# A change to a kernel

A Trainium2 kernel in Tile for eight cores. Each change is traced through the code before it is run; then its result is given, and at the end why.

## The inputs

From the reference program:

~~~python
kernel_name = 'mk_audio_tower_d1_tok_audfeat256_r4_3b5fea'
~~~

The reference program's inputs, by name, type and shape, before any split over the cores:

~~~text
x: bfloat16 [4, 750, 128]
L0_tok_kernel: bfloat16 [3, 128, 64]
L0_tok_bias: bfloat16 [64]
L0_tok_beta: bfloat16 [64]
L0_tok_moving_mean: bfloat16 [64]
L0_tok_moving_var: bfloat16 [64]
L0_attn_Wqkv: bfloat16 [64, 1536]
L0_attn_bqkv: bfloat16 [1536]
L0_attn_W0: bfloat16 [512, 64]
L0_attn_b0: bfloat16 [64]
L0_ffn_w1s: bfloat16 [255, 64]
L0_ffn_b1s: bfloat16 [255]
L0_ffn_w2s: bfloat16 [255, 64, 64]
L0_ffn_b2s: bfloat16 [255, 64]
~~~

## The kernel

This version passes the check below.

~~~python
import numpy as np
import ml_dtypes
import concourse.bass as bass
from concourse import mybir
F32 = mybir.dt.float32
BF16 = mybir.dt.bfloat16
F16 = mybir.dt.float16
ALU = mybir.AluOpType
ACTF = mybir.ActivationFunctionType
AX = mybir.AxisListType
HALF = 374
KT = 125
TT = 126
H = 8
D = 64
def input_shard_spec():
    return {}
def _consts():
    a = np.zeros((128, 256), np.float32)
    for col in range(256):
        j = col if col < 127 else col - 1
        if col == 127:
            a[127, col] = -1.0
            continue
        rights = 0
        while j > 0:
            parent = (j - 1) // 2
            right = j == 2 * parent + 2
            a[parent, col] = 1.0 if right else -1.0
            rights += int(right)
            j = parent
        a[127, col] = -float(rights)
    sel = np.zeros((128, 4, 8), np.float32)
    for two in range(2):
        for p in range(4):
            sel[64 * two:64 * two + 64, p, 2 * p + two] = 1.0
    return np.concatenate([np.eye(128, dtype=np.float32), a, sel.reshape(128, 32)], 1).astype(ml_dtypes.bfloat16)
def kernel(tc, ins, outs):
    nc = tc.nc
    V, S, G, T, SP = nc.vector, nc.scalar, nc.gpsimd, nc.tensor, nc.sync
    out = outs[0]
    const_d = nc.inline_tensor(_consts(), name="const_c")
    x = ins["x"][:, :, :].rearrange("b n c -> (b n) c")
    def two_blocks(name, width):
        ap = ins[name][:]
        return bass.AP(ap.tensor, ap.offset, [[width, 128], [127 * width, 2], [1, width]])
    def sv(v, lo, hi):
        return v.with_bounds(min_val=lo, max_val=hi)
    with (
        tc.sbuf_pool(name="w", bufs=1) as W,
        tc.sbuf_pool(name="work", bufs=2) as K,
        tc.psum_pool(name="small", bufs=2) as PS,
    ):
        big = tc.psum_pool(name="big", bufs=3)
        PB = big.__enter__()
        const = W.tile([128, 416], BF16, name="const")
        ident = const[:, 0:128]
        tree = const[:, 128:384]
        xq = W.tile([128, 2, 128], BF16, name="xq")
        xk = W.tile([128, 128], BF16, name="xk")
        xv = W.tile([128, 128], BF16, name="xv")
        xo = W.tile([128, 384], BF16, name="xo")
        kern = W.tile([128, 3, D], BF16, name="kern")
        wq = W.tile([65, 1536], BF16, name="wq")
        bn = W.tile([128, 4, D], BF16, name="bn")
        b0 = W.tile([128, D], BF16, name="b0")
        w0 = W.tile([128, 4, 2, D], BF16, name="w0")
        w1 = W.tile([128, 2, 65], BF16, name="w1")
        w2 = W.tile([128, 2, 4096], BF16, name="w2")
        b2 = W.tile([128, 2, D], BF16, name="b2")
        ET = mybir.EngineType
        eps = W.tile([128, 3], F32, name="eps")
        V.memset(eps[:, 0:1], 1e-3)
        V.memset(eps[:, 1:2], 1e-5)
        V.memset(eps[:, 2:3], float(np.log(4.0)))
        V.memset(xo[96:128, 128:384], 0.0)
        def offsets(pid):
            b, c7 = pid // 2, pid // 7
            q_off = sv(2 - b % 3, 0, 2)
            k_off = sv(2 - (pid * 2 + 1) % 3, 0, 2)
            v_off = sv(4 - (pid * 2 + 2) % 3 - c7 * 3, 0, 4)
            return q_off, k_off, v_off
        inv4 = W.tile([128, D], F32, name="inv4")
        with tc.manual_schedule(engines={ET.Activation}):
            S.dma_start(out=bn[:, 0, :], in_=ins["L0_tok_moving_var"][None, :].to_broadcast([128, D]))
            S.dma_start(out=const[:], in_=const_d[:, :])
            S.dma_start(out=kern[:], in_=ins["L0_tok_kernel"].rearrange("k c o -> c k o"))
            S.preload_act_table_set("natural_log_exp_and_others")
            offs_s = offsets(S.partition_id())
            S.activation(inv4[:], bn[:, 0, :], ACTF.Ln, bias=eps[:, 0:1])
            S.activation(inv4[:], inv4[:], ACTF.Exp, bias=eps[:, 2:3], scale=-0.5)
        with tc.manual_schedule(engines={ET.Pool}):
            for i, n in ((1, "L0_tok_bias"), (2, "L0_tok_moving_mean"), (3, "L0_tok_beta")):
                G.dma_start(out=bn[:, i, :], in_=ins[n][None, :].to_broadcast([128, D]))
            G.dma_start(out=wq[:64, :], in_=ins["L0_attn_Wqkv"][:, :])
            G.dma_start(out=wq[64:65, :], in_=ins["L0_attn_bqkv"][None, :])
            gpid = G.partition_id()
            d_off = sv((gpid % 2) * HALF + 2, 2, 376)
        offs_v = offsets(V.partition_id())
        with tc.manual_schedule(engines={ET.SP}):
            pid = SP.partition_id()
            b = pid // 2
            row_q = sv(b * 249 + (b // 3) * 3, 0, 750)
            row_k = sv((pid * HALF + 2992) // 3 + (pid // 4) * 2 + 2, 999, 1874)
            row_v = sv((pid * HALF + 5984) // 3 + ((pid + 6) // 8) * 2 + 4 - pid // 7, 1998, 2872)
            row_o = sv(pid * HALF + b * 2, 0, 2624)
            SP.dma_start(out=xq[:126, :, :], in_=x[bass.ds(row_q, 252), :].rearrange("(g p) c -> p g c", p=126))
            SP.dma_start(out=xk[:, :], in_=x[bass.ds(row_k, 128), :])
            SP.dma_start(out=xv[:, :], in_=x[bass.ds(row_v, 128), :])
            SP.dma_start(out=xo[0:125, :], in_=x[bass.ds(row_o, 375), :].rearrange("(p c) n -> p (c n)", c=3))
            SP.dma_start(out=xo[125:126, 0:128], in_=x[bass.ds(row_o + 375, 1), :])
            w0v = ins["L0_attn_W0"].rearrange("(d p two) o -> two d p o", p=4, two=2)
            for two in range(2):
                SP.dma_start(out=w0[64 * two:64 * two + 64, :, two, :], in_=w0v[two])
            SP.dma_start(out=b0[:], in_=ins["L0_attn_b0"][None, :].to_broadcast([128, D]))
            SP.dma_start(out=w1[:, :, 0:64], in_=two_blocks("L0_ffn_w1s", 64))
            SP.dma_start(out=w1[:, :, 64:65], in_=two_blocks("L0_ffn_b1s", 1))
            SP.dma_start(out=b2[:], in_=two_blocks("L0_ffn_b2s", 64))
            w2f = ins["L0_ffn_w2s"].rearrange("n d o -> n (d o)")
            for part in range(2):
                for blk in range(2):
                    SP.dma_start(out=w2[:, blk, 2048 * part:2048 * part + 2048], in_=w2f[127 * blk:127 * blk + 128, 2048 * part:2048 * part + 2048])
        shift = W.tile([128, D], F32, name="shift")
        ks = W.tile([128, 3, D], BF16, name="ks")
        ksi = W.tile([128, 3, D], F16, name="ksi")
        V.tensor_scalar(ks[:], kern[:], 0.0, 0.5, ALU.is_ge, ALU.subtract)
        V.tensor_tensor(ksi[:], ks[:], inv4[:, None, :].to_broadcast([128, 3, D]), ALU.mult)
        V.tensor_tensor(shift[:], bn[:, 1, :], bn[:, 2, :], ALU.subtract)
        V.tensor_tensor(shift[:], shift[:], inv4[:], ALU.mult)
        V.scalar_tensor_tensor(shift[:], shift[:], 0.25, bn[:, 3, :], ALU.mult, ALU.add)
        shift16 = W.tile([1, D], F16, name="shift16")
        V.tensor_copy(shift16[:], shift[0:1, :])
        lnT = W.tile([65, 4, 128], F16, name="lnT")
        ones = W.tile([1, 128], F16, name="ones")
        V.memset(ones[:], 1.0)
        V.memset(lnT[64:65, :, :], 1.0)
        ident16 = W.tile([128, 128], F16, name="ident16")
        V.tensor_copy(ident16[:], ident)
        wr = [W.tile([65, 512], BF16, name=f"wr{c}") for c in range(3)]
        for c in range(3):
            dst = wr[c][:].rearrange("j (h d) -> j d h", h=8)
            src = wq[:, c * 512:c * 512 + 512].rearrange("j (d h) -> j d h", h=8)
            if c == 2:
                G.tensor_copy(dst, src)
            else:
                S.copy(dst, src)
        xsA = W.tile([128, 512], BF16, name="xsA")
        V.memset(xsA[:, 252:256], 0.5)
        ln = [W.tile([128, D], F16, name=f"ln{i}") for i in range(4)]
        st = W.tile([128, 4, 6], F32, name="st")
        mv = W.tile([128, 4, 2], F32, name="mv")
        rs = W.tile([128, 4], F32, name="rs")
        nmr = W.tile([128, 4], F32, name="nmr")
        def tokens(srcs, col, groups, cvs, pool, tag):
            tp = pool.tile([128, 256], BF16, name="tp", tag=tag)
            at = 0
            for s in srcs:
                n = s.shape[0]
                T.transpose(tp[:, at:at + n], s, ident[:n, :n])
                at += n
            V.tensor_scalar(xsA[:, col:col + at], tp[:, 0:at], 0.0, 0.5, ALU.is_ge, ALU.subtract)
            for i, first in groups:
                for k in range(3):
                    T.matmul(cvs[:TT, i, :], lhsT=xsA[:, first + k:first + k + TT], rhs=ksi[:, k, :], start=k == 0, stop=False)
                T.matmul(cvs[:TT, i, :], lhsT=ones[:, :TT], rhs=shift16[:], start=False, stop=True)
        def normalize(lo, hi, cvs):
            for i in range(lo, hi):
                V.bn_stats(st[:TT, i, :], cvs[:TT, i, :])
            for i in range(lo, hi):
                V.bn_aggr(mv[:TT, i, :], st[:TT, i, :])
            S.activation(rs[:TT, lo:hi], mv[:TT, lo:hi, 1], ACTF.Ln, bias=eps[:TT, 1:2])
            S.activation(rs[:TT, lo:hi], rs[:TT, lo:hi], ACTF.Exp, scale=-0.5)
            V.scalar_tensor_tensor(nmr[:TT, lo:hi], mv[:TT, lo:hi, 0], -1.0, rs[:TT, lo:hi], ALU.mult, ALU.mult)
            for i in range(lo, hi):
                if i % 2 == 0:
                    V.tensor_scalar(ln[i][:TT, :], cvs[:TT, i, :], mv[:TT, i, 0:1], rs[:TT, i:i + 1], ALU.subtract, ALU.mult)
                else:
                    S.activation(ln[i][:TT, :], cvs[:TT, i, :], ACTF.Identity, bias=nmr[:TT, i:i + 1], scale=rs[:TT, i:i + 1])
            lp = PS.tile([64, 4, 128], F16, name="lp", tag="s")
            for i in range(lo, hi):
                T.transpose(lp[:, i, :TT], ln[i][:TT, :], ident16[:TT, :TT])
            V.tensor_copy(lnT[:64, lo:hi, :TT], lp[:, lo:hi, :TT])
        cv = PB.tile([128, 4, D], F32, name="cv", tag="b")
        tokens([xq[:126, 0, :], xq[:126, 1, :]], 0, ((0, 0), (1, 125)), cv, PS, "s")
        tokens([xk[:, :]], 256, ((2, 256),), cv, PS, "s")
        normalize(0, 3, cv)
        z2T = [W.tile([65, n, 128], F16, name=f"z2T{n}") for n in (2, 1)]
        for t in z2T:
            G.memset(t[:, :, :], 1.0)
        qT = W.tile([128, 4, 768], F16, name="qT")
        kT = W.tile([128, 4, 392], F16, name="kT")
        vT = W.tile([128, 4, 384], F16, name="vT")
        G.memset(qT[:, :, 744:768], 0.0)
        G.memset(vT[:, :, 372:384], 0.0)
        G.memset(kT[:, :, 376:392], 0.0)
        G.memset(w0[0:64, :, 1, :], 0.0)
        G.memset(w0[64:128, :, 0, :], 0.0)
        mhalf = W.tile([128, 1], F32, name="mhalf")
        G.memset(mhalf[:], -0.5)
        sel = W.tile([128, 4, 8], F16, name="sel")
        G.tensor_copy(sel[:], const[:, 384:416].rearrange("q (p h) -> q p h", p=4))
        shift_b0 = W.tile([128, D], F32, name="shift_b0")
        G.tensor_tensor(shift_b0[:], shift[:], b0[:], ALU.add)
        xsO = W.tile([128, 3, TT], BF16, name="xsO")
        def interleaved(t, p, off, n):
            return t[:, p, bass.ds(off, 3 * n)].rearrange("p (t c) -> p c t", c=3)
        def project(dst, c, p, rhs):
            T.matmul(dst, lhsT=wr[c][:, 128 * p:128 * p + 128], rhs=rhs, start=True, stop=True)
        def q_ab(p, qp):
            V.tensor_scalar(interleaved(qT, p, offs_v[0], 250)[:, 0:2, :], qp, 0.125, None, ALU.mult)
        def q_c(p, qp):
            S.mul(interleaved(qT, p, offs_s[0], 250)[:, 2, :], qp, 0.125)
        def q_all(p, qp):
            V.tensor_scalar(interleaved(qT, p, offs_v[0], 250), qp, 0.125, None, ALU.mult)
        def qk_proj(p):
            qa = PS.tile([128, 2, 250], F32, name="qa", tag="s")
            kp = PS.tile([128, 3, TT], F32, name="kp", tag="s")
            for c in range(2):
                project(qa[:, c, :], c, p, lnT[:, 0:2, :125])
            for c in range(3):
                project(kp[:, c, :], c, p, lnT[:, 2, :TT])
            yield
            q_ab(p, qa[:])
            S.copy(interleaved(kT, p, offs_s[1], TT), kp[:])
            qc = PS.tile([128, 250], F32, name="qc", tag="s")
            project(qc[:], 2, p, lnT[:, 0:2, :125])
            yield
            q_c(p, qc[:])
        def v_tokens():
            tp = PS.tile([128, 128], BF16, name="tpv", tag="s")
            T.transpose(tp[:], xv[:, :], ident)
            yield
            V.tensor_scalar(xsA[:, 384:512], tp[:], 0.0, 0.5, ALU.is_ge, ALU.subtract)
            cvv = PS.tile([128, D], F32, name="cvv", tag="s")
            for k in range(3):
                T.matmul(cvv[:TT, :], lhsT=xsA[:, 384 + k:384 + k + TT], rhs=ksi[:, k, :], start=k == 0, stop=False)
            T.matmul(cvv[:TT, :], lhsT=ones[:, :TT], rhs=shift16[:], start=False, stop=True)
            yield
            V.bn_stats(st[:TT, 3, :], cvv[:TT, :])
            yield
            V.bn_aggr(mv[:TT, 3, :], st[:TT, 3, :])
            S.activation(rs[:TT, 3:4], mv[:TT, 3, 1:2], ACTF.Ln, bias=eps[:TT, 1:2])
            S.activation(rs[:TT, 3:4], rs[:TT, 3:4], ACTF.Exp, scale=-0.5)
            yield
            V.tensor_scalar(ln[3][:TT, :], cvv[:TT, :], mv[:TT, 3, 0:1], rs[:TT, 3:4], ALU.subtract, ALU.mult)
            lpv = PS.tile([64, 128], F16, name="lpv", tag="s")
            T.transpose(lpv[:, :TT], ln[3][:TT, :], ident16[:TT, :TT])
            yield
            V.tensor_copy(lnT[:64, 3, :TT], lpv[:, :TT])
        def v_proj(p):
            vp = PS.tile([128, 3, TT], F32, name="vp", tag="s")
            for c in range(3):
                project(vp[:, c, :], c, p, lnT[:, 3, :TT])
            yield
            if p % 2 == 0:
                V.tensor_copy(interleaved(vT, p, offs_v[2], TT), vp[:])
            else:
                S.copy(interleaved(vT, p, offs_s[2], TT), vp[:])
        hb = W.tile([128, 3, D], F32, name="hb")
        def own_tokens():
            op = PS.tile([128, 3, 128], BF16, name="op", tag="s")
            for c in range(3):
                T.transpose(op[:, c, :TT], xo[:TT, 128 * c:128 * c + 128], ident[:TT, :TT])
            yield
            V.tensor_scalar(xsO[:], op[:, :, :TT], 0.0, 0.5, ALU.is_ge, ALU.subtract)
            oc = PS.tile([128, 3, D], F32, name="oc", tag="s")
            for c in range(3):
                for k in range(3):
                    m, cc = (c + k) // 3, (c + k) % 3
                    T.matmul(oc[:KT, c, :], lhsT=xsO[:, cc, m:m + KT], rhs=ks[:, k, :], start=k == 0, stop=k == 2)
            yield
            V.tensor_tensor(hb[:KT], oc[:KT], inv4[:KT, None, :].to_broadcast([KT, 3, D]), ALU.mult)
            G.tensor_tensor(hb[:KT], hb[:KT], shift_b0[:KT, None, :].to_broadcast([KT, 3, D]), ALU.add)
        w1T = W.tile([65, 2, 128], BF16, name="w1T")
        def tree_weights():
            wp = PS.tile([65, 2, 128], BF16, name="wp", tag="s")
            for blk in range(2):
                T.transpose(wp[:, blk, :], w1[:, blk, :], ident)
            yield
            S.copy(w1T[:], wp[:])
            G.memset(w1T[:64, 0, 127:128], 0.0)
            G.memset(w1T[64:65, 0, 127:128], 1.0)
        Gt = W.tile([128, 3, H, D], F16, name="Gt")
        nm = W.tile([128, 3, H], F32, name="nm")
        sm = W.tile([128, 3, H], F32, name="sm")
        dg = W.tile([128, 3, H], F32, name="dg")
        def g_tile(c):
            gp = PS.tile([128, 512], F32, name="gp", tag="s")
            for p in range(4):
                T.matmul(gp[:KT, 128 * p:128 * p + 128], lhsT=vT[:, p, 4 + c:4 + c + 373:3], rhs=w0[:, p, :, :].rearrange("q t o -> q (t o)"), start=True, stop=True)
            yield
            (S.copy if c == 1 else V.tensor_copy)(Gt[:KT, c].rearrange("p h o -> p (h o)"), gp[:KT, :])
        def diag_products(prods):
            for c in range(3):
                prods[c] = K.tile([128, 4, 128], F16, name="prod", bufs=3)
                qd = qT[:, :, bass.ds(d_off + c, 375)].rearrange("p h (t c) -> p h t c", c=3)[:, :, :, 0]
                G.tensor_tensor(prods[c][:, :, :KT], kT[:, :, 2 + c:2 + c + 373:3], qd, ALU.mult)
            yield
        def diag(prods):
            dq = PS.tile([128, 3, H], F32, name="dq", tag="s")
            for c in range(3):
                for p in range(4):
                    T.matmul(dq[:KT, c, :], lhsT=prods[c][:, p, :KT], rhs=sel[:, p, :], start=p == 0, stop=p == 3)
            yield
            V.tensor_copy(dg[:KT], dq[:KT])
        sps = {}
        def scores(u):
            c, h = divmod(u, H)
            p, p0 = h // 2, 64 * (h % 2)
            sp = sps[u] = PB.tile([128, 2, 512], F32, name="sp", tag="b")
            for s in range(2):
                T.matmul(sp[:, s, :374], lhsT=kT[p0:p0 + 64, p, 2 + c:2 + c + 382:3], rhs=qT[p0:p0 + 64, p, 2 + 374 * s:376 + 374 * s], start=True, stop=True)
        def softmax(u):
            c, h = divmod(u, H)
            sp = sps.pop(u)
            V.tensor_reduce(nm[:KT, c, h:h + 1], sp[:KT, :, :374], axis=AX.XY, op=ALU.max, negate=True)
            junk = K.tile([128, 2, 374], BF16, name="junk")
            S.activation(junk[:KT], sp[:KT, :, :374], ACTF.Exp, bias=nm[:KT, c, h:h + 1], accum_out=sm[:KT, c, h:h + 1])
        ew = W.tile([128, 3, H], F32, name="ew")
        rw = W.tile([128, 3, H], F32, name="rw")
        aw = W.tile([128, 3, H], F32, name="aw")
        gm = W.tile([128, 3, H, D], F16, name="gm")
        h2 = W.tile([128, 3, D], F32, name="h2")
        z2 = W.tile([128, 3, D], F16, name="z2")
        st2 = W.tile([128, 3, 6], F32, name="st2")
        mv2 = W.tile([128, 3, 2], F32, name="mv2")
        rs2 = W.tile([128, 3], F32, name="rs2")
        hps = {}
        def weigh_1(c, lo, hi):
            V.tensor_tensor(ew[:KT, c, lo:hi], dg[:KT, c, lo:hi], nm[:KT, c, lo:hi], ALU.add)
            V.reciprocal(rw[:KT, c, lo:hi], sm[:KT, c, lo:hi])
            S.activation(ew[:KT, c, lo:hi], ew[:KT, c, lo:hi], ACTF.Exp)
        def weigh_2(c, lo, hi, eng):
            V.tensor_tensor(aw[:KT, c, lo:hi], ew[:KT, c, lo:hi], rw[:KT, c, lo:hi], ALU.mult)
            eng.tensor_tensor(gm[:KT, c, lo:hi, :], Gt[:KT, c, lo:hi, :], aw[:KT, c, lo:hi, None].to_broadcast([KT, hi - lo, D]), ALU.mult)
        def mix(c, lo, hi):
            if lo == 0:
                hps[c] = PS.tile([128, D], F32, name="hp", tag="s")
            for h in range(lo, hi):
                T.matmul(hps[c][:], lhsT=ident16[:KT, :], rhs=gm[:KT, c, h, :], start=h == 0, stop=h == H - 1)
        def add_h(c):
            V.tensor_tensor(h2[:KT, c, :], hps.pop(c)[:KT, :], hb[:KT, c, :], ALU.add)
        def norm_stats(cs):
            for c in cs:
                V.bn_stats(st2[:KT, c, :], h2[:KT, c, :])
            for c in cs:
                V.bn_aggr(mv2[:KT, c, :], st2[:KT, c, :])
            lo, hi = cs[0], cs[-1] + 1
            G.tensor_scalar(rs2[:KT, lo:hi], mv2[:KT, lo:hi, 1], 1e-5, None, ALU.add)
            G.tensor_tensor(rs2[:KT, lo:hi], rs2[:KT, lo:hi], mhalf[:KT, 0:1].to_broadcast([KT, hi - lo]), ALU.pow)
        def norm_apply(cs):
            for c in cs:
                V.tensor_scalar(z2[:KT, c, :], h2[:KT, c, :], mv2[:KT, c, 0:1], rs2[:KT, c:c + 1], ALU.subtract, ALU.mult)
            zp = PS.tile([64, 2, 128], F16, name="zp", tag="s")
            for i, c in enumerate(cs):
                T.transpose(zp[:, i, :KT], z2[:KT, c, :], ident16[:KT, :KT])
            return zp
        class Paths:
            def __init__(self, n):
                self.n = n
                self.zT = z2T[0] if n == 2 else z2T[1]
                self.al = W.tile([128, 2, n, 128], F32, name=f"al{n}")
                self.g = W.tile([128, n, 128], BF16, name=f"g{n}")
                self.pw = W.tile([128, 2, n, 128], BF16, name=f"pw{n}")
            def copy(self, zp):
                V.tensor_copy(self.zT[:64, :, :KT], zp[:, 0:self.n, :KT])
            def logits(self):
                self.lg = PS.tile([128, 2, self.n, 128], F32, name="lg", tag="s")
                for blk in range(2):
                    T.matmul(self.lg[:, blk], lhsT=w1T[:, blk, :], rhs=self.zT[:], start=True, stop=True)
            def turns(self):
                V.tensor_scalar(self.g[:], self.lg[:, 0], 0.0, None, ALU.is_gt)
                S.activation(self.al[:], self.lg[:], ACTF.Abs)
            def tree(self):
                self.cp = PS.tile([128, 2, self.n, 128], F32, name="cp", tag="s")
                for blk in range(2):
                    T.matmul(self.cp[:, blk], lhsT=tree[:, 128 * blk:128 * blk + 128], rhs=self.g[:], start=True, stop=True)
            def gelu(self, i):
                S.activation(self.al[:, :, i], self.al[:, :, i], ACTF.Gelu)
            def weights(self, i):
                V.scalar_tensor_tensor(self.pw[:, :, i], self.cp[:, :, i], -0.5, self.al[:, :, i], ALU.is_ge, ALU.mult)
        pws, accs, wes, sums = {}, {}, {}, {}
        def leaf_weights(c, q):
            pw = pws[c]
            wes[c, q] = [PW.tile([128, 512], F32, name="we", tag="we") for _ in range(2)]
            for s in (1, 0):
                for blk in range(2):
                    T.matmul(wes[c, q][s][:], lhsT=pw[:, blk, :], rhs=w2[:, blk, 1024 * q + 512 * s:1024 * q + 512 * s + 512], start=blk == 0, stop=blk == 1)
        def leaf_scale(c, q):
            we = wes.pop((c, q))
            zzs = []
            for s in (1, 0):
                zz = K.tile([128, 8, D], BF16, name=f"zz{s}", bufs=4)
                src = we[s][:KT, :].rearrange("p (d o) -> p d o", d=8)
                d0 = 16 * q + 8 * s
                xb = z2[:KT, c, d0:d0 + 8, None].to_broadcast([KT, 8, D])
                if s == 1:
                    ev = K.tile([128, 8, D], BF16, name="ev", bufs=3)
                    S.copy(ev[:KT], src)
                    G.tensor_tensor(zz[:KT], ev[:KT], xb, ALU.mult)
                else:
                    V.tensor_tensor(zz[:KT], src, xb, ALU.mult)
                zzs.insert(0, zz)
            sums[c, q] = zzs
        def leaf_add(c, q):
            if (c, q) == (2, 3):
                sums[c, q] = [sums.pop((c, 2))] + sums[c, q]
                return
            a, b_ = sums[c, q]
            V.tensor_tensor(a[:KT], a[:KT], b_[:KT], ALU.add)
            sums[c, q] = a
            if q % 2 == 1:
                prev = sums.pop((c, q - 1))
                V.tensor_tensor(a[:KT], a[:KT], prev[:KT], ALU.add)
                sums[c, q] = [a]
        def leaf_sum(c, q):
            if q % 2 == 0:
                return
            if q == 1:
                accs[c] = PS.tile([128, D], F32, name="acc", tag="s")
                for blk in range(2):
                    T.matmul(accs[c][:], lhsT=pws[c][:, blk, :], rhs=b2[:, blk, :], start=blk == 0, stop=False)
            parts = sums.pop((c, q))
            for i, zz in enumerate(parts):
                for dd in range(8):
                    T.matmul(accs[c][:], lhsT=ident[:KT, :], rhs=zz[:KT, dd, :], start=False, stop=q == 3 and i == len(parts) - 1 and dd == 7)
        grp = [list(range(8))]
        mine = [W.tile([128, n, D], BF16, name=f"mine{n}") for n in (2, 1)]
        every = [W.tile([128, 8, n, D], BF16, name=f"every{n}") for n in (2, 1)]
        for t in mine:
            G.memset(t[96:128, :, :], 0.0)
        oap = out[:, :, :]
        def send(i, first, rows):
            n = 2 - i
            with tc.collective(replica_groups=grp, shared_outs=[every[i][:]], sems=1) as cc:
                (recv,) = cc.sems
                cc.remote_dma_broadcast_einops(every[i][:].rearrange("p r c o -> p r (c o)"), mine[i][:].rearrange("p c o -> p (c o)"), remote_sem=recv, repeat="R p f -> S p R f")
                cc.wait_inc(recv, 16, acquire=[every[i][:]])
            SP.dma_start(out=bass.AP(oap.tensor, oap.offset + first * D, [[3 * D, rows], [HALF * D, 8], [1, n * D]]), in_=every[i][:rows].rearrange("p r c o -> p r (c o)"))
        prods = {}
        fibers = {4: [v_tokens(), diag_products(prods)], 10: [diag(prods)], 2: [qk_proj(3)], 16: [own_tokens()]}
        for p in range(4):
            fibers.setdefault(9 + p, []).append(v_proj(p))
        for c in range(3):
            fibers.setdefault(13 + c, []).append(g_tile(c))
        fibers.setdefault(6, []).append(tree_weights())
        pa, pb = Paths(2), Paths(1)
        def late():
            weigh_1(slice(0, 2), 0, 8)
            yield
            weigh_2(0, 0, 8, G)
            yield
            weigh_2(1, 0, 8, G)
            mix(0, 0, 8)
            yield
            add_h(0)
            mix(1, 0, 8)
            yield
            add_h(1)
            norm_stats([0, 1])
            yield
            yield
            zp = norm_apply([0, 1])
            yield
            pa.copy(zp)
            pa.logits()
            weigh_1(2, 0, 6)
        with tc.manual_schedule(engines={ET.PE, ET.Activation, ET.DVE}):
            qps = [PB.tile([128, 4, 256], F32, name="qp", tag="b") for _ in range(2)]
            kps = [PS.tile([128, 3, TT], F32, name="kp", tag="s") for _ in range(2)]
            def first(p):
                for c in range(3):
                    project(qps[p][:, c, 0:250], c, p, lnT[:, 0:2, :125])
                yield
                for c in range(3):
                    project(kps[p][:, c, :], c, p, lnT[:, 2, :TT])
                yield
            f0, f1 = first(0), first(1)
            next(f0)
            next(f0)
            q_all(0, qps[0][:, 0:3, 0:250])
            S.copy(interleaved(kT, 0, offs_s[1], TT), kps[0][:])
            next(f1)
            scores(0)
            next(f1)
            scores(1)
            q_all(1, qps[1][:, 0:3, 0:250])
            S.copy(interleaved(kT, 1, offs_s[1], TT), kps[1][:])
            live = [qk_proj(2)]
            next(live[0])
            fibers[16].append(late())
            for u in range(24):
                softmax(u)
                live += fibers.get(u, [])
                live = [f for f in live if next(f, 0) is None]
                if u + 2 < 24:
                    scores(u + 2)
            assert not live, live
        big.__exit__(None, None, None)
        with tc.psum_pool(name="leaf", bufs=6) as PW, tc.manual_schedule(engines={ET.PE, ET.Activation, ET.DVE}):
            warm = PW.tile([128, 512], F32, name="warm", tag="we")
            for n in range(8):
                T.matmul(warm[:], lhsT=ident, rhs=w2[:, 0, 512 * n:512 * n + 512], start=True, stop=True)
            pa.turns()
            weigh_1(2, 6, 8)
            weigh_2(2, 0, 6, G)
            pa.tree()
            mix(2, 0, 6)
            weigh_2(2, 6, 8, V)
            mix(2, 6, 8)
            pa.gelu(0)
            pa.gelu(1)
            add_h(2)
            norm_stats([2])
            pa.weights(0)
            pa.weights(1)
            pws[0], pws[1], pws[2] = pa.pw[:, :, 0], pa.pw[:, :, 1], pb.pw[:, :, 0]
            units = [(c, q) for c in range(3) for q in range(4)]
            leaf_weights(*units[0])
            zp = norm_apply([2])
            for u in units[1:3]:
                leaf_weights(*u)
            for n, u in enumerate(units):
                leaf_scale(*u)
                if n == 0:
                    pb.copy(zp)
                    pb.logits()
                if n == 1:
                    pb.turns()
                    pb.tree()
                if n == 2:
                    pb.gelu(0)
                    pb.weights(0)
                if n + 3 < len(units):
                    leaf_weights(*units[n + 3])
                if n > 0:
                    leaf_add(*units[n - 1])
                    leaf_sum(*units[n - 1])
                    c, q = units[n - 1]
                    if q == 3:
                        V.tensor_tensor(mine[0][:KT, c, :], accs[c][:KT, :], h2[:KT, c, :], ALU.add)
                if n == 8:
                    send(0, 0, 125)
            leaf_add(2, 3)
            leaf_sum(2, 3)
            V.tensor_tensor(mine[1][:KT, 0, :], accs[2][:KT, :], h2[:KT, 2, :], ALU.add)
        send(1, 2, 124)
~~~

## The check

Each version is built for the chip and then run in the instruction-level simulator with its race detector on. The run must end, and the outputs must be finite and agree with the reference within bounds. A version can fail by a data race, a semaphore race, a deadlock, NaN or inf, wrong values, a read of memory that it has not written, or a refusal by the build. The simulator fills memory that was never written with NaN and refuses most reads of bytes that still belong to an earlier tile. Tile gives a tile its slot at its first write; tiles of one tag take their slots in the order in which the code first writes them, while other ready work may be reordered; a deadlock over slots is found when the kernel is built. The race detector takes semaphore waits and drains, with what follows from them, as order. Queue order serves between TensorE's matmuls and transposes, except in the row-tile case below; on another engine it does not order a compute instruction's write after an earlier compute instruction's read, whatever the distance. It also counts as data races, when nothing orders them, two engines on one PSUM bank and 32-partition quadrant, reads included; two matmuls from different row tiles of one tiling mode into one bank and quadrant; and two Pool instructions in which different Q7 cores both read or both write the same 16 partitions, the cores being counted from each operand's start partition. A wait on an engine's compute instruction covers its earlier compute instructions. Most reads of SBUF or PSUM bytes last written under another tensor's name are refused, padding included.

## Change 1, to the kernel above

~~~diff
--- before.py
+++ after.py
@@ -76,26 +76,24 @@
         V.memset(xo[96:128, 128:384], 0.0)
         def offsets(pid):
             b, c7 = pid // 2, pid // 7
-            q_off = sv(2 - b % 3, 0, 2)
+            q_off = (sv(4 - b % 3, 2, 4), sv(2 - b % 3, 0, 2))
             k_off = sv(2 - (pid * 2 + 1) % 3, 0, 2)
             v_off = sv(4 - (pid * 2 + 2) % 3 - c7 * 3, 0, 4)
             return q_off, k_off, v_off
         inv4 = W.tile([128, D], F32, name="inv4")
         with tc.manual_schedule(engines={ET.Activation}):
+            S.preload_act_table_set("natural_log_exp_and_others")
             S.dma_start(out=bn[:, 0, :], in_=ins["L0_tok_moving_var"][None, :].to_broadcast([128, D]))
             S.dma_start(out=const[:], in_=const_d[:, :])
             S.dma_start(out=kern[:], in_=ins["L0_tok_kernel"].rearrange("k c o -> c k o"))
-            S.preload_act_table_set("natural_log_exp_and_others")
             offs_s = offsets(S.partition_id())
-            S.activation(inv4[:], bn[:, 0, :], ACTF.Ln, bias=eps[:, 0:1])
-            S.activation(inv4[:], inv4[:], ACTF.Exp, bias=eps[:, 2:3], scale=-0.5)
+            S.dma_start(out=wq[:64, :], in_=ins["L0_attn_Wqkv"][:, :])
         with tc.manual_schedule(engines={ET.Pool}):
             for i, n in ((1, "L0_tok_bias"), (2, "L0_tok_moving_mean"), (3, "L0_tok_beta")):
                 G.dma_start(out=bn[:, i, :], in_=ins[n][None, :].to_broadcast([128, D]))
-            G.dma_start(out=wq[:64, :], in_=ins["L0_attn_Wqkv"][:, :])
             G.dma_start(out=wq[64:65, :], in_=ins["L0_attn_bqkv"][None, :])
             gpid = G.partition_id()
-            d_off = sv((gpid % 2) * HALF + 2, 2, 376)
+            half = sv(gpid % 2, 0, 1)
         offs_v = offsets(V.partition_id())
         with tc.manual_schedule(engines={ET.SP}):
             pid = SP.partition_id()
@@ -121,78 +119,79 @@
                 for blk in range(2):
                     SP.dma_start(out=w2[:, blk, 2048 * part:2048 * part + 2048], in_=w2f[127 * blk:127 * blk + 128, 2048 * part:2048 * part + 2048])
         shift = W.tile([128, D], F32, name="shift")
+        shift16 = W.tile([1, D], F16, name="shift16")
         ks = W.tile([128, 3, D], BF16, name="ks")
         ksi = W.tile([128, 3, D], F16, name="ksi")
-        V.tensor_scalar(ks[:], kern[:], 0.0, 0.5, ALU.is_ge, ALU.subtract)
-        V.tensor_tensor(ksi[:], ks[:], inv4[:, None, :].to_broadcast([128, 3, D]), ALU.mult)
-        V.tensor_tensor(shift[:], bn[:, 1, :], bn[:, 2, :], ALU.subtract)
-        V.tensor_tensor(shift[:], shift[:], inv4[:], ALU.mult)
-        V.scalar_tensor_tensor(shift[:], shift[:], 0.25, bn[:, 3, :], ALU.mult, ALU.add)
-        shift16 = W.tile([1, D], F16, name="shift16")
-        V.tensor_copy(shift16[:], shift[0:1, :])
         lnT = W.tile([65, 4, 128], F16, name="lnT")
         ones = W.tile([1, 128], F16, name="ones")
-        V.memset(ones[:], 1.0)
-        V.memset(lnT[64:65, :, :], 1.0)
         ident16 = W.tile([128, 128], F16, name="ident16")
-        V.tensor_copy(ident16[:], ident)
         wr = [W.tile([65, 512], BF16, name=f"wr{c}") for c in range(3)]
-        for c in range(3):
-            dst = wr[c][:].rearrange("j (h d) -> j d h", h=8)
-            src = wq[:, c * 512:c * 512 + 512].rearrange("j (d h) -> j d h", h=8)
-            if c == 2:
-                G.tensor_copy(dst, src)
-            else:
-                S.copy(dst, src)
         xsA = W.tile([128, 512], BF16, name="xsA")
-        V.memset(xsA[:, 252:256], 0.5)
         ln = [W.tile([128, D], F16, name=f"ln{i}") for i in range(4)]
         st = W.tile([128, 4, 6], F32, name="st")
         mv = W.tile([128, 4, 2], F32, name="mv")
         rs = W.tile([128, 4], F32, name="rs")
         nmr = W.tile([128, 4], F32, name="nmr")
-        def tokens(srcs, col, groups, cvs, pool, tag):
-            tp = pool.tile([128, 256], BF16, name="tp", tag=tag)
-            at = 0
-            for s in srcs:
-                n = s.shape[0]
-                T.transpose(tp[:, at:at + n], s, ident[:n, :n])
-                at += n
-            V.tensor_scalar(xsA[:, col:col + at], tp[:, 0:at], 0.0, 0.5, ALU.is_ge, ALU.subtract)
-            for i, first in groups:
+        def reorder(eng_copy, c):
+            eng_copy(wr[c][:].rearrange("j (h d) -> j d h", h=8), wq[:, c * 512:c * 512 + 512].rearrange("j (d h) -> j d h", h=8))
+        def conv(cv, first, k):
+            T.matmul(cv[:TT, 0:D], lhsT=xsA[:, first + k:first + k + TT], rhs=ksi[:, k, :], start=k == 0, stop=False)
+        def conv_shift(cv):
+            T.matmul(cv[:TT, 0:D], lhsT=ones[:, :TT], rhs=shift16[:], start=False, stop=True)
+        with tc.manual_schedule(engines={ET.DVE, ET.Activation, ET.PE}):
+            V.memset(lnT[64:65, :, :], 1.0)
+            V.memset(ones[:], 1.0)
+            V.tensor_copy(ident16[:], ident)
+            V.tensor_scalar(ks[:], kern[:], 0.0, 0.5, ALU.is_ge, ALU.subtract)
+            S.activation(inv4[:], bn[:, 0, :], ACTF.Ln, bias=eps[:, 0:1])
+            S.activation(inv4[:], inv4[:], ACTF.Exp, bias=eps[:, 2:3], scale=-0.5)
+            V.tensor_tensor(ksi[:], ks[:], inv4[:, None, :].to_broadcast([128, 3, D]), ALU.mult)
+            tp = PS.tile([128, 256], BF16, name="tp", tag="s")
+            T.transpose(tp[:, 0:126], xq[:126, 0, :], ident[:126, :126])
+            T.transpose(tp[:, 126:252], xq[:126, 1, :], ident[:126, :126])
+            V.tensor_scalar(xsA[:, 0:252], tp[:, 0:252], 0.0, 0.5, ALU.is_ge, ALU.subtract)
+            tpk = PS.tile([128, 128], BF16, name="tpk", tag="s")
+            T.transpose(tpk[:], xk[:, :], ident)
+            V.tensor_scalar(xsA[:, 256:384], tpk[:], 0.0, 0.5, ALU.is_ge, ALU.subtract)
+            V.tensor_tensor(shift[:], bn[:, 1, :], bn[:, 2, :], ALU.subtract)
+            V.tensor_tensor(shift[:], shift[:], inv4[:], ALU.mult)
+            V.scalar_tensor_tensor(shift16[:], shift[0:1, :], 0.25, bn[0:1, 3, :], ALU.mult, ALU.add)
+            cvs = [PB.tile([128, 512], F32, name="cv", tag="b") for _ in range(3)]
+            for i, start in enumerate((0, 124, 256)):
                 for k in range(3):
-                    T.matmul(cvs[:TT, i, :], lhsT=xsA[:, first + k:first + k + TT], rhs=ksi[:, k, :], start=k == 0, stop=False)
-                T.matmul(cvs[:TT, i, :], lhsT=ones[:, :TT], rhs=shift16[:], start=False, stop=True)
-        def normalize(lo, hi, cvs):
-            for i in range(lo, hi):
-                V.bn_stats(st[:TT, i, :], cvs[:TT, i, :])
-            for i in range(lo, hi):
+                    conv(cvs[i], start, k)
+            for i in range(3):
+                conv_shift(cvs[i])
+            reorder(S.copy, 0)
+            for i in range(3):
+                V.bn_stats(st[:TT, i, :], cvs[i][:TT, 0:D])
+            for i in range(3):
                 V.bn_aggr(mv[:TT, i, :], st[:TT, i, :])
-            S.activation(rs[:TT, lo:hi], mv[:TT, lo:hi, 1], ACTF.Ln, bias=eps[:TT, 1:2])
-            S.activation(rs[:TT, lo:hi], rs[:TT, lo:hi], ACTF.Exp, scale=-0.5)
-            V.scalar_tensor_tensor(nmr[:TT, lo:hi], mv[:TT, lo:hi, 0], -1.0, rs[:TT, lo:hi], ALU.mult, ALU.mult)
-            for i in range(lo, hi):
-                if i % 2 == 0:
-                    V.tensor_scalar(ln[i][:TT, :], cvs[:TT, i, :], mv[:TT, i, 0:1], rs[:TT, i:i + 1], ALU.subtract, ALU.mult)
-                else:
-                    S.activation(ln[i][:TT, :], cvs[:TT, i, :], ACTF.Identity, bias=nmr[:TT, i:i + 1], scale=rs[:TT, i:i + 1])
+            S.activation(rs[:TT, 0:3], mv[:TT, 0:3, 1], ACTF.Ln, bias=eps[:TT, 1:2])
+            S.activation(rs[:TT, 0:3], rs[:TT, 0:3], ACTF.Exp, scale=-0.5)
+            reorder(V.tensor_copy, 1)
+            V.scalar_tensor_tensor(nmr[:TT, 1:2], mv[:TT, 1:2, 0], -1.0, rs[:TT, 1:2], ALU.mult, ALU.mult)
+            V.tensor_scalar(ln[2][:TT, :], cvs[2][:TT, 0:D], mv[:TT, 2, 0:1], rs[:TT, 2:3], ALU.subtract, ALU.mult)
+            S.activation(ln[1][:TT, :], cvs[1][:TT, 0:D], ACTF.Identity, bias=nmr[:TT, 1:2], scale=rs[:TT, 1:2])
+            V.tensor_scalar(ln[0][:TT, :], cvs[0][:TT, 0:D], mv[:TT, 0, 0:1], rs[:TT, 0:1], ALU.subtract, ALU.mult)
+            reorder(S.copy, 2)
             lp = PS.tile([64, 4, 128], F16, name="lp", tag="s")
-            for i in range(lo, hi):
+            for i in (2, 1, 0):
                 T.transpose(lp[:, i, :TT], ln[i][:TT, :], ident16[:TT, :TT])
-            V.tensor_copy(lnT[:64, lo:hi, :TT], lp[:, lo:hi, :TT])
-        cv = PB.tile([128, 4, D], F32, name="cv", tag="b")
-        tokens([xq[:126, 0, :], xq[:126, 1, :]], 0, ((0, 0), (1, 125)), cv, PS, "s")
-        tokens([xk[:, :]], 256, ((2, 256),), cv, PS, "s")
-        normalize(0, 3, cv)
+            V.tensor_copy(lnT[:64, 0:3, :TT], lp[:, 0:3, :TT])
         z2T = [W.tile([65, n, 128], F16, name=f"z2T{n}") for n in (2, 1)]
         for t in z2T:
             G.memset(t[:, :, :], 1.0)
-        qT = W.tile([128, 4, 768], F16, name="qT")
+        qT = W.tile([128, 2, 4, 392], F16, name="qT")
         kT = W.tile([128, 4, 392], F16, name="kT")
+        kz = W.tile([128, 2, 4, 392], F16, name="kz")
         vT = W.tile([128, 4, 384], F16, name="vT")
-        G.memset(qT[:, :, 744:768], 0.0)
+        G.memset(qT[:, :, :, 376:392], 0.0)
         G.memset(vT[:, :, 372:384], 0.0)
         G.memset(kT[:, :, 376:392], 0.0)
+        G.memset(kz[:, :, :, 376:392], 0.0)
+        G.memset(kz[64:128, 0, :, 0:376], 0.0)
+        G.memset(kz[0:64, 1, :, 0:376], 0.0)
         G.memset(w0[0:64, :, 1, :], 0.0)
         G.memset(w0[64:128, :, 0, :], 0.0)
         mhalf = W.tile([128, 1], F32, name="mhalf")
@@ -200,32 +199,43 @@
         sel = W.tile([128, 4, 8], F16, name="sel")
         G.tensor_copy(sel[:], const[:, 384:416].rearrange("q (p h) -> q p h", p=4))
         shift_b0 = W.tile([128, D], F32, name="shift_b0")
-        G.tensor_tensor(shift_b0[:], shift[:], b0[:], ALU.add)
+        G.tensor_scalar(shift_b0[:], shift[:], 0.25, None, ALU.mult)
+        G.tensor_tensor(shift_b0[:], shift_b0[:], bn[:, 3, :], ALU.add)
+        G.tensor_tensor(shift_b0[:], shift_b0[:], b0[:], ALU.add)
         xsO = W.tile([128, 3, TT], BF16, name="xsO")
         def interleaved(t, p, off, n):
             return t[:, p, bass.ds(off, 3 * n)].rearrange("p (t c) -> p c t", c=3)
         def project(dst, c, p, rhs):
             T.matmul(dst, lhsT=wr[c][:, 128 * p:128 * p + 128], rhs=rhs, start=True, stop=True)
-        def q_ab(p, qp):
-            V.tensor_scalar(interleaved(qT, p, offs_v[0], 250)[:, 0:2, :], qp, 0.125, None, ALU.mult)
-        def q_c(p, qp):
-            S.mul(interleaved(qT, p, offs_s[0], 250)[:, 2, :], qp, 0.125)
-        def q_all(p, qp):
-            V.tensor_scalar(interleaved(qT, p, offs_v[0], 250), qp, 0.125, None, ALU.mult)
+        def q_proj(p, i, pool, tag):
+            qp = pool.tile([128, 3, TT], F32, name="qp", tag=tag)
+            for c in range(3):
+                project(qp[:, c, :], c, p, lnT[:, i, :TT])
+            return qp
+        def k_proj(p, pool, tag):
+            kp = pool.tile([128, 3, TT], F32, name="kp", tag=tag)
+            for c in range(3):
+                project(kp[:, c, :], c, p, lnT[:, 2, :TT])
+            return kp
+        def q_store(p, i, qp):
+            if i == 0:
+                V.tensor_scalar(interleaved(qT[:, 0], p, offs_v[0][0], TT), qp[:], 0.125, None, ALU.mult)
+            else:
+                S.mul(interleaved(qT[:, 1], p, offs_s[0][1], TT), qp[:], 0.125)
+        def k_store(p, kp):
+            S.copy(interleaved(kT, p, offs_s[1], TT), kp[:])
+            for two in range(2):
+                p0 = 64 * two
+                G.tensor_copy(kz[p0:p0 + 64, two, p, 0:384], kT[p0:p0 + 64, p, 0:384])
         def qk_proj(p):
-            qa = PS.tile([128, 2, 250], F32, name="qa", tag="s")
-            kp = PS.tile([128, 3, TT], F32, name="kp", tag="s")
-            for c in range(2):
-                project(qa[:, c, :], c, p, lnT[:, 0:2, :125])
-            for c in range(3):
-                project(kp[:, c, :], c, p, lnT[:, 2, :TT])
-            yield
-            q_ab(p, qa[:])
-            S.copy(interleaved(kT, p, offs_s[1], TT), kp[:])
-            qc = PS.tile([128, 250], F32, name="qc", tag="s")
-            project(qc[:], 2, p, lnT[:, 0:2, :125])
-            yield
-            q_c(p, qc[:])
+            kp = k_proj(p, PS, "s")
+            qa = q_proj(p, 0, PS, "s")
+            yield
+            k_store(p, kp)
+            q_store(p, 0, qa)
+            qb = q_proj(p, 1, PS, "s")
+            yield
+            q_store(p, 1, qb)
         def v_tokens():
             tp = PS.tile([128, 128], BF16, name="tpv", tag="s")
             T.transpose(tp[:], xv[:, :], ident)
@@ -233,8 +243,8 @@
             V.tensor_scalar(xsA[:, 384:512], tp[:], 0.0, 0.5, ALU.is_ge, ALU.subtract)
             cvv = PS.tile([128, D], F32, name="cvv", tag="s")
             for k in range(3):
-                T.matmul(cvv[:TT, :], lhsT=xsA[:, 384 + k:384 + k + TT], rhs=ksi[:, k, :], start=k == 0, stop=False)
-            T.matmul(cvv[:TT, :], lhsT=ones[:, :TT], rhs=shift16[:], start=False, stop=True)
+                conv(cvv, 384, k)
+            conv_shift(cvv)
             yield
             V.bn_stats(st[:TT, 3, :], cvv[:TT, :])
             yield
@@ -293,7 +303,7 @@
         def diag_products(prods):
             for c in range(3):
                 prods[c] = K.tile([128, 4, 128], F16, name="prod", bufs=3)
-                qd = qT[:, :, bass.ds(d_off + c, 375)].rearrange("p h (t c) -> p h t c", c=3)[:, :, :, 0]
+                qd = qT[:, bass.ds(half, 1), :, 4 + c:4 + c + 373:3][:, 0]
                 G.tensor_tensor(prods[c][:, :, :KT], kT[:, :, 2 + c:2 + c + 373:3], qd, ALU.mult)
             yield
         def diag(prods):
@@ -306,10 +316,10 @@
         sps = {}
         def scores(u):
             c, h = divmod(u, H)
-            p, p0 = h // 2, 64 * (h % 2)
+            p = h // 2
             sp = sps[u] = PB.tile([128, 2, 512], F32, name="sp", tag="b")
             for s in range(2):
-                T.matmul(sp[:, s, :374], lhsT=kT[p0:p0 + 64, p, 2 + c:2 + c + 382:3], rhs=qT[p0:p0 + 64, p, 2 + 374 * s:376 + 374 * s], start=True, stop=True)
+                T.matmul(sp[:, s, :374], lhsT=kz[:, h % 2, p, 2 + c:2 + c + 382:3], rhs=qT[:, s, p, 4:378], start=True, stop=True)
         def softmax(u):
             c, h = divmod(u, H)
             sp = sps.pop(u)
@@ -466,26 +476,24 @@
             pa.logits()
             weigh_1(2, 0, 6)
         with tc.manual_schedule(engines={ET.PE, ET.Activation, ET.DVE}):
-            qps = [PB.tile([128, 4, 256], F32, name="qp", tag="b") for _ in range(2)]
-            kps = [PS.tile([128, 3, TT], F32, name="kp", tag="s") for _ in range(2)]
-            def first(p):
-                for c in range(3):
-                    project(qps[p][:, c, 0:250], c, p, lnT[:, 0:2, :125])
-                yield
-                for c in range(3):
-                    project(kps[p][:, c, :], c, p, lnT[:, 2, :TT])
-                yield
-            f0, f1 = first(0), first(1)
-            next(f0)
-            next(f0)
-            q_all(0, qps[0][:, 0:3, 0:250])
-            S.copy(interleaved(kT, 0, offs_s[1], TT), kps[0][:])
-            next(f1)
+            kp0 = k_proj(0, PS, "s")
+            qp0 = [q_proj(0, i, PB, "b") for i in range(2)]
+            kp1 = k_proj(1, PS, "s")
+            for two, copy, offs in ((0, V.tensor_copy, offs_v), (1, S.copy, offs_s)):
+                p0 = 64 * two
+                copy(interleaved(kz[p0:p0 + 64, two], 0, offs[1], TT), kp0[p0:p0 + 64])
+            for i in range(2):
+                q_store(0, i, qp0[i])
+            qp1 = q_proj(1, 0, PS, "s")
             scores(0)
-            next(f1)
+            k_store(1, kp1)
+            q_store(1, 0, qp1)
+            qp1 = q_proj(1, 1, PS, "s")
             scores(1)
-            q_all(1, qps[1][:, 0:3, 0:250])
-            S.copy(interleaved(kT, 1, offs_s[1], TT), kps[1][:])
+            q_store(1, 1, qp1)
+            for two in range(2):
+                p0 = 64 * two
+                G.tensor_copy(kT[p0:p0 + 64, 0, 0:384], kz[p0:p0 + 64, two, 0, 0:384])
             live = [qk_proj(2)]
             next(live[0])
             fibers[16].append(late())
~~~

### Trace

1. Hunks in order.
 - `offsets`: `q_off` becomes a pair, `4 - b % 3` and `2 - b % 3`.
 - Queues: the ACT table preload moves first, the `wq` load moves to ACT, and the two `inv4` activations move later. Pool computes `half` instead of `d_off`.
 - Prologue: `tokens` and `normalize` are unrolled into a manual block. `cvs` are three "b" tiles, and `tp`, `tpk`, `lp` use tag "s". Group 1 starts at 124, and the memset of `xsA[:, 252:256]` is removed.
 - `shift` loses its 0.25 and beta. `shift16` takes them directly, and `shift_b0` is rebuilt on Pool.
 - `qT` becomes [128,2,4,392]. A new `kz` [128,2,4,392] gets memsets.
 - `q_proj`, `k_proj`, `q_store` and `k_store` replace the old helpers. Pool copies between `kT` and `kz` over columns 0:384.
 - `diag_products` indexes `qT` by `half`. `scores` contracts all 128 partitions of `kz` and `qT`.
 - The first projections of the main block are rewritten.

2. Is the convolution window still inside written columns? `xsA[:, first + k:first + k + TT]` with first 124 and k 2 ends at 252, and `xsA[:, 0:252]` is written. First 256 ends at 384, and first 384 ends at 512. The dropped memset covered columns that nothing reads now.

3. Do the query columns land right? Group 0 holds tokens 0..125 and group 1 holds 124..249. Query j satisfies 3t + c = j + b%3. In half 0 the column is 4 - b%3 + j + b%3 = 4 + j. In half 1, with j = 374 + j', the local index is j' + 374 + b%3 - 372 = j' + 2 + b%3, plus offset 2 - b%3, which gives 4 + j'. Scores read 4:378. The writes cover 378 columns from offset 0..2 or 2..4, so 4..377 is always written. The largest end is 382, below 392. The values agree.

4. Diagonal read: `qT[:, bass.ds(half, 1), :, 4 + c:4 + c + 373:3]` has 125 elements, and for c = 2 it reaches column 378. With offset 0 the write stops at 377, and `G.memset(qT[:, :, :, 376:392], 0.0)` supplies column 378. That element is position 374, which `send(1, 2, 124)` drops.

5. Shift arithmetic: `shift16` is (bias − mean)·inv4·0.25 + beta on row 0. `shift_b0` applies 0.25, beta and b0 in three Pool steps. The results equal the old ones, and no other line reads `shift`.

6. PSUM in the prologue: each `cvs` tile sits in its own "b" slot of two banks (the tag's maximum is `sp`, two banks). The three groups open at once therefore do not share a bank. The Trainium skill's PSUM page says a second `first_mm` clears bits only in its own bank × quadrants, so the late `conv_shift` still accumulates. `ln[1]` on ACT and `ln[0]`, `ln[2]` on DVE read different banks.

7. Slots: "s" has two slots. `tp` and `tpk` are freed by DVE before `lp`. In the main block the order is `kp0`, `kp1`, then `qp1` (waits for the copies of `kp0`), second `qp1` (waits for the ACT copy of `kp1`), then `kp` and `qa` of `qk_proj(2)`. Each release comes from DVE or ACT work that needs no later PE instruction. "b" takes three `cvs`, two `qp`, `sp` 0 in the third slot, and `sp` 1 in the slot of one of the two `qp0` tiles. No cycle appears.

8. Loop order: `qk_proj(2)` ends at u = 1, before `scores(4)` at u = 2. `qk_proj(3)` starts at u = 2, stores at u = 3 and u = 4, and `scores(6)` is issued at the end of u = 4. `diag_products` follows it in `live` at u = 4. At u = 23 nothing of this remains. The order of reads after writes holds.

9. Are the scores' `kz` operands defined? `2 + c:2 + c + 382:3` has 128 elements, columns 2..385. The zero halves come from the memsets over 0:376 and 376:392. The active half has 378 columns from `k_off` ≤ 2, then copied or memset zeros. Every column from 2 up is defined.

10. Is every byte of the Pool copies defined? `G.tensor_copy(kz[p0:p0 + 64, two, p, 0:384], kT[p0:p0 + 64, p, 0:384])` reads `kT` from column 0. The writers of `kT` for p ≥ 1 are `G.memset(kT[:, :, 376:392], 0.0)` and `S.copy(interleaved(kT, p, offs_s[1], TT), kp[:])`, which begins at `k_off` = 2 − (2·pid + 1) % 3. Core 0 gives 1, core 1 gives 2, core 2 gives 0, and core 3 gives 1. So on core 0 column 0, and on core 1 columns 0 and 1, have no writer before the copy.

11. Does another line fill them? For p = 0 the copy runs the other way, `G.tensor_copy(kT[p0:p0 + 64, 0, 0:384], kz[p0:p0 + 64, two, 0, 0:384])`. The memsets of `kz[64:128, 0, :, 0:376]` and `kz[0:64, 1, :, 0:376]` cover only the halves that are not copied. The active half starts at `k_off` too. No writer exists there either. Both tiles are in `W` with one buffer and their own names, so no earlier contents count.

12. Could the read be harmless? The copied columns 0 and 1 are never consumed: scores start at column 2 and the diagonal at 2 + c. Output values are therefore not touched. But the check names a read of memory not written as a failure in itself. The unchanged line `G.memset(mine[i]…)`, written as `G.memset(t[96:128, :, :], 0.0)`, clears rows that are sent but not stored to `out`, which suits a check at the read.

13. Pool cores: a copy starting at partition 64 counts its cores from there, while `diag_products` reads all 128 partitions of `kT`. The `kz` memset precedes the ACT copy to `kz` that waits for it, and the first `k_store` waits for a later ACT copy, so the overlapping writes at 376:384 are ordered. For the shared reads of `kT` at p = 3 by the copy and by `diag_products`, no printed wait lies between; whether Tile adds one is not shown. This is a second, less certain suspicion, and it lies later in the run.

14. Weighing: layout, sums, PSUM and slots hold. The certain fault, on every schedule and on most cores, is the read of columns 0 and 1 below `k_off` by the Pool copies, met at `k_store(1)` or at the `kT` copy of p = 0. The simulator would meet NaN fill there, so a report as NaN on the way is the near alternative. The possible Pool read overlap ranks below. The forecast is refusal for a read of memory never written.

Verdict before the run: it reads memory that it has not written, or goes out of bounds (chance of passing: 17 in 100).

### Result

The version read memory that it had not written, or went out of bounds.

~~~text
concourse.bass_interp.WorkerFailure: Worker process crashed during simulation: 1 (exit code 1), 2 (exit code 1), 4 (exit code 1), 5 (exit code 1), 7 (exit code 1), 8 (exit code 1)
Worker 1 raised RuntimeError: Attempt to read data for sbuf tensor kT_245 (id: 43) accessed memory that's partially uninitialized
(The other workers' errors are in this exception's `raised`, and on stderr.)
~~~

## Trying a fix

Step 10 found it. Worker 1 is core 0, which reads `kT` column 0 unwritten. The crashed workers 1, 2, 4, 5, 7 and 8 are the cores with `k_off` 1 or 2. Both Pool copies must start at column 2, the first that `scores` and `diag_products` use.

~~~diff
--- before.py
+++ after.py
@@ -227,5 +227,5 @@
             for two in range(2):
                 p0 = 64 * two
-                G.tensor_copy(kz[p0:p0 + 64, two, p, 0:384], kT[p0:p0 + 64, p, 0:384])
+                G.tensor_copy(kz[p0:p0 + 64, two, p, 2:384], kT[p0:p0 + 64, p, 2:384])
         def qk_proj(p):
             kp = k_proj(p, PS, "s")
@@ -494,5 +494,5 @@
             for two in range(2):
                 p0 = 64 * two
-                G.tensor_copy(kT[p0:p0 + 64, 0, 0:384], kz[p0:p0 + 64, two, 0, 0:384])
+                G.tensor_copy(kT[p0:p0 + 64, 0, 2:384], kz[p0:p0 + 64, two, 0, 2:384])
             live = [qk_proj(2)]
             next(live[0])
~~~

With `k_off` at most 2, the projections and the tail memsets define columns 2 to 383 on every core, so both copies read written bytes. Both sides shrink alike, so no value moves and no space is added. The open risk is a race that the early stop hid: Pool copies starting at partition 64 against the reads of all 128 partitions in `diag_products`. Passing is the likelier outcome. Chance of passing: 72 in 100.

The patched version passed the check.

The patched version passed, which confirms that the reads of columns 0 and 1 were the fault the check met, and no race over the Pool copies showed; it was not run on a chip. The patch cures the fault at both copies and gives up no overlap and no part of the change. The two hunks ran only together, so the one for p = 0 is not proven alone. Starting at column 2 is one cure and not the only one: writing columns 0 and 1 before the copies would also leave no unwritten byte in them (not run).

## Why change 1 failed

The rule comes from the check and the message: a copy may not read bytes that were never written, whether or not its result is used.

Before the change no line read `kT` below column 2: `scores` and `diag_products` both start at `2 + c`, and `k_off` is at most 2, so the runtime offset never left a hole in what was read.

On a chip the stray values would be copied into columns 0 and 1, which nothing consumes (not run).

The trace in hindsight. The forecast of the trace was right. Step 10 decided it, by comparing the copy's start at column 0 with `k_off`; step 11 ruled out another writer.

One side remark is too broad. Step 12 says the `mine` memset "clears rows that are sent but not stored to `out`". It clears rows 96 to 127, and rows 96 to 124 of the first send are later written and stored; only rows 125 to 127 fit the words there (row 124 too in the second send). Step 1 is too broad about the `wq` load: only rows 0 to 63 move to ACT, and the load of `wq[64:65, :]` stays on Pool.

Step 14 left two places open. The name `kT` points to the `k_store` copy, since the p = 0 copy reads `kz`.

Step 13's doubt about shared Pool reads of `kT` rested on a wait not printed. The patched version still has those copies starting at partition 64 and passed, which settles it for the simulator only.

To carry over. When a new whole-range copy reads a tile that is filled at a runtime offset, compare the copy's first and last columns with the written range at every value of the offset, including columns nobody uses afterwards.
